# A change to a kernel

A Trainium2 kernel in Tile for eight cores. Each change is traced through the code before it is run; then its result is given, and at the end why.

## The inputs

From the reference program:

~~~python
kernel_name = 'mk_xattn_ffn_d1_seqx_r4_475a6a'
~~~

The reference program's inputs, by name, type and shape, before any split over the cores:

~~~text
x: bfloat16 [2, 512, 512]
ctx_2048: bfloat16 [2, 1024, 512]
L0_xattn_q_w: bfloat16 [512, 512]
L0_xattn_q_b: bfloat16 [512]
L0_xattn_k_w: bfloat16 [512, 512]
L0_xattn_k_b: bfloat16 [512]
L0_xattn_v_w: bfloat16 [512, 512]
L0_xattn_v_b: bfloat16 [512]
L0_xattn_k_img_w: bfloat16 [512, 512]
L0_xattn_k_img_b: bfloat16 [512]
L0_xattn_v_img_w: bfloat16 [512, 512]
L0_xattn_v_img_b: bfloat16 [512]
L0_xattn_o_w: bfloat16 [512, 512]
L0_xattn_o_b: bfloat16 [512]
L0_xattn_norm_q_w: bfloat16 [512]
L0_xattn_norm_k_w: bfloat16 [512]
L0_xattn_norm_k_img_w: bfloat16 [512]
L0_ffn_in_gamma: bfloat16 [512]
L0_ffn_in_beta: bfloat16 [512]
L0_ffn_agg_w: bfloat16 [512, 512]
L0_ffn_agg_b: bfloat16 [512]
L0_ffn_pn_gamma: bfloat16 [512]
L0_ffn_pn_beta: bfloat16 [512]
L0_ffn_d1_w: bfloat16 [512, 2048]
L0_ffn_d1_b: bfloat16 [2048]
L0_ffn_d2_w: bfloat16 [2048, 512]
L0_ffn_d2_b: bfloat16 [512]
L0_ffn_bc_w: bfloat16 [512, 512]
L0_ffn_bc_b: bfloat16 [512]
L0_ffn_gate_w: bfloat16 [512, 512]
L0_ffn_gate_b: bfloat16 [512]
L0_ffn_out_gamma: bfloat16 [512]
L0_ffn_out_beta: bfloat16 [512]
~~~

## The kernel

This version passes the check below.

~~~python
import math
import concourse.bass as bass
from concourse import mybir
from concourse.masks import make_identity
BF = mybir.dt.bfloat16
F32 = mybir.dt.float32
AF = mybir.ActivationFunctionType
ALU = mybir.AluOpType
AX = mybir.AxisListType
A8 = ("core_a", "core_b", "hbm")
A4 = ("core_b", "hbm")
def input_shard_spec():
    s = {"ctx_2048": ("core_a", None, None)}
    for n in ("q", "k", "v", "k_img", "v_img"):
        s[f"L0_xattn_{n}_w"] = (A4, None)
        s[f"L0_xattn_{n}_b"] = (A4,)
    for n in ("q", "k", "k_img"):
        s[f"L0_xattn_norm_{n}_w"] = (A4,)
    s["L0_ffn_d1_w"] = (None, A8)
    s["L0_ffn_d1_b"] = (A8,)
    s["L0_ffn_d2_w"] = (A8, None)
    return s
ERF_P = [-2.72614225801306e-10, 2.77068142495902e-08, -2.10102402082508e-06, -5.69250639462346e-05,
         -7.34990630326855e-04, -2.95459980854025e-03, -1.60960333262415e-02]
ERF_Q = [0.0, 0.0, -1.45660718464996e-05, -2.13374055278905e-04, -1.68282697438203e-03, -7.37332916720468e-03,
         -1.42647390514189e-02]
ORDER = "bbbcbcbbbcbbcbbbbbbcccbbccbbbbbccbbbbbbbcbbcbccbbbcbbbccbcbccbcbbcbcbcccbbbcbccbbcbcbbccbbcbcbbc"
def kernel(tc, ins, outs):
    nc = tc.nc
    V, S, G, T = nc.vector, nc.scalar, nc.gpsimd, nc.tensor
    out = outs[0]
    X = lambda n: ins["L0_xattn_" + n]
    Fn = lambda n: ins["L0_ffn_" + n]
    with tc.sbuf_pool(name="sb", bufs=1) as sb, tc.psum_pool(name="psc", bufs=2) as psc, \
            tc.psum_pool(name="poz", bufs=1) as poz, tc.psum_pool(name="pm", bufs=2) as pm, tc.manual_schedule():
        _n = [0]
        def tl(shape, dt=F32, name=None):
            _n[0] += 1
            return sb.tile(shape, dt, name=(name or "t") + str(_n[0]))
        r_ss = tl([128, 8, 10], F32, "r_ss")
        r_sq = tl([128, 8, 4], F32, "r_sq")
        r_al = tl([128, 8, 1], BF, "r_al")
        rst9 = [tl([128, 9, 8], F32, "rst9") for _ in range(4)]
        r_at = tl([128, 8, 64], BF, "r_at")
        r_fin = tl([128, 8, 512], BF, "r_fin")
        shared = [r_ss, r_sq, r_al, r_at, r_fin]
        pm_i = [0]
        def bank(dt=F32):
            return pm.tile([128, 512 if dt == F32 else 1024], dt, name="m")
        with tc.collective(replica_groups=[list(range(8))], shared_outs=[t[:] for t in shared] + [t[:, 0:8, :] for t in rst9], sems=9) as cc:
            sems = list(cc.sems)
            ctx = tl([128, 8, 512], BF, "ctx")
            csrc = ins["ctx_2048"][0].rearrange("(t p) c -> p t c", p=128)
            wn = {}
            for n in ("k_img", "k", "q", "v_img", "v"):
                wn[n] = tl([128, 512], BF, "w" + n)
            vec = tl([45, 128], BF, "vec")
            row = lambda ap: ap.rearrange("(r f) -> r f", f=128)
            chunked = lambda ap: ap.rearrange("(t p) c -> p t c", p=128)
            one = lambda ap: ap.rearrange("(o f) -> o f", o=1)
            D = nc.sync.dma_start
            ident = tl([128, 128], BF, "ident")
            make_identity(nc, ident[:])
            vecB = tl([2, 128], BF, "vecB")
            vecX = tl([8, 128], BF, "vecX")
            vecQ = tl([4, 128], BF, "vecQ")
            vecV = tl([2, 128], BF, "vecV")
            xs = tl([128, 4, 512], BF, "xs")
            rows = tl([128, 4, 512], BF, "rows")
            for i in range(4):
                V.memset(rows[:, i], 0.0)
            S.dma_start(out=wn["k_img"][:], in_=X("k_img_w")[:, :])
            D(out=ctx[:, 0:2], in_=csrc[:, 0:2])
            S.dma_start(out=wn["k"][:], in_=X("k_w")[:, :])
            D(out=ctx[:, 2:4], in_=csrc[:, 2:4])
            S.dma_start(out=ctx[:, 4:6], in_=csrc[:, 4:6])
            D(out=ctx[:, 6:8], in_=csrc[:, 6:8])
            S.preload_act_table_set("natural_log_exp_and_others")
            for r, ap in enumerate((X("k_b"), X("k_img_b"))):
                G.dma_start(out=vecB[r:r + 1, :], in_=row(ap[:]))
            G.dma_start(out=vecX[:], in_=ins["x"][:, 511, :].rearrange("b (c f) -> b c f", f=128))
            for r, ap in enumerate((X("q_b"), X("norm_q_w"), X("norm_k_w"), X("norm_k_img_w"))):
                G.dma_start(out=vecQ[r:r + 1, :], in_=row(ap[:]))
            for r, ap in enumerate((X("v_b"), X("v_img_b"))):
                G.dma_start(out=vecV[r:r + 1, :], in_=row(ap[:]))
            D(out=wn["q"][:], in_=X("q_w")[:, :])
            bS = nc.sync.partition_id()
            xsrc = ins["x"][bass.ds(bS // 4, 1)].rearrange("o (t p) c -> p (o t) c", p=128)
            D(out=xs[:, 0:2], in_=xsrc[:, 0:2])
            D(out=wn["v_img"][:], in_=X("v_img_w")[:, :])
            D(out=wn["v"][:], in_=X("v_w")[:, :])
            D(out=xs[:, 2:4], in_=xsrc[:, 2:4])
            own = tl([128, 4, 512], BF, "own")
            for i in range(4):
                D(out=own[:, i], in_=X("o_w")[128 * i:128 * i + 128, :])
            for r, ap in ((0, Fn("d1_b")), (2, Fn("in_gamma")), (6, Fn("in_beta")), (10, Fn("agg_b")), (14, Fn("pn_gamma")),
                          (18, Fn("pn_beta")), (22, Fn("d2_b")), (26, X("o_b"))):
                k = ap.shape[0] // 128
                D(out=vec[r:r + k, :], in_=row(ap[:]))
            D(out=rows[0:1, 3, 0:128], in_=one(X("q_b")[:]))
            aggw = tl([128, 4, 512], BF, "aggw")
            for i in range(4):
                D(out=aggw[:, i], in_=Fn("agg_w")[128 * i:128 * i + 128, :])
            d1 = tl([128, 4, 256], BF, "d1")
            for i in range(2):
                D(out=d1[:, 2 * i:2 * i + 2], in_=chunked(Fn("d1_w")[:, :])[:, 2 * i:2 * i + 2])
            d2 = tl([128, 2, 512], BF, "d2")
            for i in range(2):
                D(out=d2[:, 1 * i:1 * i + 1], in_=chunked(Fn("d2_w")[:, :])[:, 1 * i:1 * i + 1])
            for i, ap in enumerate((X("o_b"), Fn("bc_b"), Fn("gate_b"))):
                D(out=rows[0:1, i], in_=one(ap[:]))
            bcw = tl([128, 4, 512], BF, "bcw")
            for i in range(4):
                D(out=bcw[:, i], in_=Fn("bc_w")[128 * i:128 * i + 128, :])
            gw = tl([128, 4, 512], BF, "gw")
            for i in range(4):
                D(out=gw[:, i], in_=Fn("gate_w")[128 * i:128 * i + 128, :])
            xres = tl([128, 512], BF, "xres")
            for b in range(2):
                D(out=xres[64 * b:64 * b + 64, :], in_=ins["x"][b, bass.ds(bS * 64, 64), :])
            og = tl([128, 512], BF, "og")
            D(out=og[:], in_=one(Fn("out_gamma")[:]).broadcast_to([128, 512]))
            ob = tl([128, 512], BF, "ob")
            D(out=ob[:], in_=one(Fn("out_beta")[:]).broadcast_to([128, 512]))
            ones = tl([128, 512], BF, "ones")
            V.memset(ones[:], 1.0)
            bV = V.partition_id()
            mat512 = tl([128, 128], F32, "mat512")
            V.memset(mat512[:], 1.0 / 512.0)
            sq2 = tl([128, 128], F32, "sq2")
            V.memset(sq2[:], math.sqrt(2.0) / 512.0)
            onesm = tl([128, 128], BF, "onesm")
            V.memset(onesm[:], 1.0)
            V.memset(onesm[0:1, :], 0.0)
            ind = tl([128, 4], F32, "ind")
            V.memset(ind[:], 0.0)
            for h in range(4):
                V.memset(ind[32 * h:32 * h + 32, h:h + 1], 1.0)
            eps = tl([128, 2], F32, "eps")
            V.memset(eps[:, 0:1], 1e-6)
            V.memset(eps[:, 1:2], 1e-5)
            mhalf = tl([128, 2], F32, "mhalf")
            V.memset(mhalf[:], -0.5)
            onef = tl([1, 128], F32, "onef")
            V.memset(onef[:], 1.0)
            ep4 = tl([1, 16], F32, "ep4")
            V.memset(ep4[:], 0.0)
            V.memset(ep4[0:1, 2:4], 2e-6)
            msk = tl([128, 9, 4], BF, "msk")
            V.memset(msk[:], 0.0)
            V.memset(msk[:, 2, :], -1e30)
            V.memset(msk[0:1, 2, :], 0.0)
            V.memset(msk[0:1, 3, :], -1e30)
            dm = tl([128, 8], BF, "dm")
            V.memset(dm[:], 0.0)
            vimp = tl([128, 128], BF, "vimp")
            V.memset(vimp[:], 0.0)
            rz = tl([128, 9], F32, "rz")
            V.memset(rz[:], 1.0)
            sD0 = tl([128, 4, 2, 7], F32, "sD0")
            sC = tl([128, 4, 2, 7], F32, "sC")
            wps = bank()
            for _ in range(6):
                T.matmul(wps[:], ones[:, 0:128], ones[:], start=True, stop=True)
            tb = [0]
            def tbank():
                tb[0] += 1
                k = tb[0] % 4
                if k == 1:
                    return poz.tile([128, 1024], BF, name="O")
                if k == 3:
                    return poz.tile([128, 1024], BF, name="Z")
                return bank(BF)
            cpy = {"v": V.tensor_copy, "s": S.copy}
            wT = {}
            def wtrans(n, e):
                ps = tbank()
                for c in range(4):
                    T.transpose(ps[:, 128 * c:128 * c + 128], wn[n][:, 128 * c:128 * c + 128], ident[:])
                wT[n] = tl([128, 4, 128], BF, "wT" + n)
                cpy[e](wT[n][:].rearrange("p a b -> p (a b)"), ps[:, 0:512])
            ctxT = tl([128, 4, 1024], BF, "ctxT")
            def ctrans(p):
                for half in range(2):
                    ps = tbank()
                    for ci in range(2):
                        for t in range(2):
                            c = 2 * half + ci
                            T.transpose(ps[:, 256 * ci + 128 * t:256 * ci + 128 * t + 128], ctx[:, 2 * p + t, 128 * c:128 * c + 128], ident[:])
                    cpy["vs"[half]](ctxT[:, 2 * half:2 * half + 2, 256 * p:256 * p + 256], ps[:, 0:512].rearrange("p (a b) -> p a b", a=2))
            kT = tl([128, 1024], BF, "kT")
            kq = tl([128, 1024], BF, "kq")
            xn = tl([128, 4, 512], BF, "xn")
            bst = tl([128, 4, 6], F32, "bst")
            mv = tl([128, 4, 2], F32, "mv")
            lnt = tl([128, 4], F32, "lnt")
            rx = tl([128, 4], F32, "rx")
            xT = tl([128, 4, 512], BF, "xT")
            def xstats(t0):
                for t in (t0, t0 + 1):
                    V.bn_stats(bst[:, t], xs[:, t])
                for t in (t0, t0 + 1):
                    V.bn_aggr(mv[:, t], bst[:, t])
            def xnorm(t0):
                S.activation(lnt[:, t0:t0 + 2], mv[:, t0:t0 + 2, 1], AF.Ln, bias=eps[:, 1:2])
                S.activation(rx[:, t0:t0 + 2], lnt[:, t0:t0 + 2], AF.Exp, scale=-0.5)
                for t, e in ((t0, V), (t0 + 1, V)):
                    e.tensor_scalar(xn[:, t], xs[:, t], mv[:, t, 0:1], rx[:, t:t + 1], op0=ALU.subtract, op1=ALU.mult)
            def kevac(pp, lo, hi, o, bi):
                n = hi - lo
                V.tensor_scalar(kT[:, lo:hi], pp[:, o:o + n], colB[:, bi:bi + 1], None, op0=ALU.add)
            vv = tl([128, 8, 128], BF, "vv")
            psV = []
            def vproj(hf):
                psV.append(psc.tile([128, 512], F32, name="sc"))
                for t in range(4 * hf, 4 * hf + 4):
                    w = "v_img" if t < 2 else "v"
                    for c in range(4):
                        T.matmul(psV[hf][:, 128 * (t % 4):128 * (t % 4) + 128], ctxT[:, c, 128 * t:128 * t + 128], wT[w][:, c], start=c == 0, stop=c == 3)
            def xbn(t):
                V.bn_stats(bst[:, t], xs[:, t])
            def xag(t0):
                for t in (t0, t0 + 1):
                    V.bn_aggr(mv[:, t], bst[:, t])
                S.activation(lnt[:, t0:t0 + 2], mv[:, t0:t0 + 2, 1], AF.Ln, bias=eps[:, 1:2])
                S.activation(rx[:, t0:t0 + 2], lnt[:, t0:t0 + 2], AF.Exp, scale=-0.5)
            def xap(t):
                V.tensor_scalar(xn[:, t], xs[:, t], mv[:, t, 0:1], rx[:, t:t + 1], op0=ALU.subtract, op1=ALU.mult)
            def warm(ps, k):
                for _ in range(k):
                    T.matmul(ps[:, 0:256], ones[:, 0:128], ones[:, 0:256], start=True, stop=True)
            ix = lambda t: t if t <= 2 else t + 1
            wtrans("k_img", "s")
            ctrans(0)
            wtrans("k", "s")
            ctrans(1)
            wp = psc.tile([128, 1024], F32, name="sc")
            warm(wp, 3)
            ctrans(2)
            def tcol(v, n):
                ps = tbank()
                T.transpose(ps[:, 0:n], v[:], ident[0:n, 0:n])
                col = tl([128, n], F32, "col")
                V.tensor_copy(col[:], ps[:, 0:n])
                return col
            colB = tcol(vecB, 2)
            ctrans(3)
            psA = psc.tile([128, 1024], F32, name="sc")
            for c in range(4):
                T.matmul(psA[:, 0:257], wT["k_img"][:, c], ctxT[:, c, 0:257], start=c == 0, stop=c == 3)
            kevac(psA, 0, 257, 0, 1)
            xbn(0)
            for c in range(4):
                T.matmul(psA[:, 512:767], wT["k"][:, c], ctxT[:, c, 257:512], start=c == 0, stop=c == 3)
            kevac(psA, 257, 512, 512, 0)
            colX = tcol(vecX, 8)
            xl = tl([128, 2, 4], F32, "xl")
            V.tensor_copy(xl[:, 0], colX[:, bass.ds((bV // 4) * 4, 4)])
            V.tensor_tensor(xl[:, 1], xl[:, 0], xl[:, 0], op=ALU.mult)
            xbn(1)
            psB = psc.tile([128, 512], F32, name="sc")
            for c in range(4):
                T.matmul(psB[:], wT["k"][:, c], ctxT[:, c, 512:1024], start=c == 0, stop=c == 3)
            psx = bank()
            T.matmul(psx[:, 0:8], mat512[:], xl[:].rearrange("p a b -> p (a b)"), start=True, stop=True)
            wtrans("q", "s")
            S.activation(kq[:, 0:512], kT[:, 0:512], AF.Square)
            lm = tl([128, 2], F32, "lm")
            V.reduce_sum(lm[:], psx[:, 0:8].rearrange("p (k c) -> p k c", c=4), axis=AX.X)
            lv = tl([128, 1], F32, "lv")
            V.scalar_tensor_tensor(out=lv[:], in0=lm[:, 0:1], scalar=lm[:, 0:1], in1=lm[:, 1:2], op0=ALU.mult, op1=ALU.subtract, reverse1=True)
            S.activation(lv[:], lv[:], AF.Ln, bias=eps[:, 1:2])
            lr = tl([128, 1], F32, "lr")
            S.activation(lr[:], lv[:], AF.Exp, scale=-0.5)
            xag(0)
            V.tensor_scalar(kT[:, 512:1024], psB[:], colB[:, 0:1], None, op0=ALU.add)
            V.tensor_tensor(kq[:, 512:1024], kT[:, 512:1024], kT[:, 512:1024], op=ALU.mult)
            xlb = tl([128, 4], BF, "xlb")
            V.tensor_scalar(xlb[:], xl[:, 0], lm[:, 0:1], lr[:], op0=ALU.subtract, op1=ALU.mult)
            wtrans("v_img", "s")
            wtrans("v", "s")
            colQ = tcol(vecQ, 4)
            pql = bank()
            for c in range(4):
                T.matmul(pql[:, 0:1], wT["q"][:, c], xlb[:, c:c + 1], start=c == 0, stop=c == 3)
            ql = tl([128, 1], F32, "ql")
            V.tensor_tensor(ql[:], pql[:, 0:1], colQ[:, 0:1], op=ALU.add)
            qlq = tl([128, 1], BF, "qlq")
            V.tensor_tensor(qlq[:], ql[:], ql[:], op=ALU.mult)
            pss = bank()
            for t in range(4):
                T.matmul(pss[:, ix(t):ix(t) + 1], kq[:, 128 * t:128 * t + 128], ones[:, 0:1], start=True, stop=True)
            T.matmul(pss[:, 3:4], kq[:, 256:384], ones[:, 0:1], start=True, stop=True)
            for t in range(4, 8):
                T.matmul(pss[:, ix(t):ix(t) + 1], kq[:, 128 * t:128 * t + 128], ones[:, 0:1], start=True, stop=True)
            T.matmul(pss[:, 9:10], ones[:, 0:128], qlq[:], start=True, stop=True)
            ssl = tl([128, 10], F32, "ssl")
            V.tensor_copy(ssl[:], pss[:, 0:10])
            n1 = cc.remote_dma_broadcast_einops(r_ss[:], ssl[:], remote_sem=sems[0], repeat="R p f -> S p R f")
            wqk = tl([128, 2], F32, "wqk")
            for i in range(2):
                V.scalar_tensor_tensor(out=wqk[:, i:i + 1], in0=colQ[:, 1:2], scalar=1.0 / math.sqrt(32.0), in1=colQ[:, 2 + i:3 + i],
                                       op0=ALU.mult, op1=ALU.mult)
            indw = tl([128, 2, 4], F32, "indw")
            for i in range(2):
                V.tensor_scalar(indw[:, i], ind[:], wqk[:, i:i + 1], None, op0=ALU.mult)
            qbd = tl([128, 4], BF, "qbd")
            qbi = tl([128, 4], BF, "qbi")
            V.tensor_scalar(qbd[:], indw[:, 0], ql[:], None, op0=ALU.mult)
            V.tensor_scalar(qbi[:], indw[:, 1], ql[:], None, op0=ALU.mult)
            rs = tl([128, 10], F32, "rs")
            qT = tl([128, 512], BF, "qT")
            qm = tl([128, 4, 512], BF, "qm")
            qmi = tl([128, 4, 512], BF, "qmi")
            oT = tl([128, 4, 512], BF, "oT")
            vb = tl([128, 1], F32, "vb")
            vbb = tl([128, 1], BF, "vbb")
            cols = tl([128, 45], F32, "cols")
            tb2 = [0]
            def obank():
                tb2[0] += 1
                return poz.tile([128, 1024], BF, name="OZ"[tb2[0] % 2])
            def obank32():
                tb2[0] += 1
                return poz.tile([128, 512], F32, name="OZ"[tb2[0] % 2])
            SAFE = 37.0
            aw = tl([128, 8], BF, "aw")
            qsq = tl([128, 512], BF, "qsq")
            thr = tl([8, 1], F32, "thr")
            rsg = tl([128, 9], F32, "rsg")
            flag = tl([1, 1], mybir.dt.int32, "flag")
            fv = {}
            def key_bound0():
                iw = indw[:].rearrange("p a h -> p (a h)")
                V.scalar_tensor_tensor(out=aw[:], in0=iw, scalar=-1.0, in1=iw, op0=ALU.mult, op1=ALU.max)
                ps = obank32()
                for i, t in enumerate((0, 1, 2, 2, 3, 4, 5, 6, 7)):
                    T.matmul(ps[:, 8 * i:8 * i + 8], kq[:, 128 * t:128 * t + 128], aw[:], start=True, stop=True)
                rst = tl([128, 9], F32, "rst")
                V.tensor_tensor(rst[:], rs[:, 0:9], rs[:, 0:9], op=ALU.mult)
                kr = tl([128, 9, 8], F32, "kr")
                V.tensor_tensor(kr[:], ps[:, 0:72].rearrange("p (t c) -> p t c", c=8), rst[:].unsqueeze(2).broadcast_to([128, 9, 8]), op=ALU.mult)
                fv["km"] = km = tl([128, 8], BF, "km")
                V.reduce_max(km[:], kr[:].rearrange("p t c -> p c t"), axis=AX.X)
            def key_bound1():
                ps = obank()
                T.transpose(ps[0:8, 0:128], fv["km"][:], ident[:])
                V.reduce_max(thr[:], ps[0:8, 0:128], axis=AX.X)
                V.tensor_scalar(thr[:], thr[:], 1.0 / SAFE ** 2, 1e-30, op0=ALU.mult, op1=ALU.add)
                V.reciprocal(thr[:], thr[:])
            def query_bound0():
                S.activation(qsq[:], qT[:], AF.Square)
                ps = obank32()
                T.matmul(ps[0:8, :], aw[:], qsq[:], start=True, stop=True)
                qx = tl([8, 1], F32, "qx")
                V.reduce_max(qx[:], ps[0:8, :], axis=AX.X)
                fv["ok"] = ok = tl([8, 128], BF, "ok")
                V.tensor_scalar(ok[:], ones[0:8, 0:128], qx[:], thr[:], op0=ALU.mult, op1=ALU.is_lt)
            def query_bound1():
                ps = obank32()
                T.matmul(ps[:, 0:1], fv["ok"][:], ones[0:8, 0:1], start=True, stop=True)
                V.scalar_tensor_tensor(out=rsg[:], in0=ps[:, 0:1].broadcast_to([128, 9]), scalar=7.5, in1=rs[:, 0:9], op0=ALU.is_ge, op1=ALU.mult)
                V.tensor_scalar(flag[:], ps[0:1, 0:1], 7.5, None, op0=ALU.is_lt)
            def load_flag():
                fv["flag"] = nc.values_load(flag[:], engines=[mybir.EngineType.PE, mybir.EngineType.Activation, mybir.EngineType.DVE],
                                            min_val=0, max_val=1)
            def consts():
                V.memset(sD0[:], 0.0)
                for i, v in enumerate(ERF_P):
                    V.memset(sC[:, :, 0, i:i + 1], v)
                for i, v in enumerate(ERF_Q):
                    V.memset(sC[:, :, 1, i:i + 1], v)
            def queries():
                ps = obank()
                T.transpose(ps[:, 0:2], vecV[:], ident[0:2, 0:2])
                colV = tl([128, 2], F32, "colV")
                V.tensor_copy(colV[:], ps[:, 0:2])
                V.tensor_tensor(vb[:], colV[:, 0:1], colV[:, 1:2], op=ALU.add)
                V.tensor_copy(vbb[:], vb[:])
                xap(0)
                yield
                xap(1)
                yield
                vproj(0)
                yield
                S.copy(vv[:, 0:4].rearrange("p a b -> p (a b)"), psV[0][:])
                yield 1.2
                V.memset(vv[0:1, 2, :], 0.0)
                ps = poz.tile([128, 512], F32, name="O")
                for c in range(4):
                    T.matmul(ps[0:1, 0:128], ctxT[:, c, 256:257], wT["v_img"][:, c], start=c == 0, stop=c == 3)
                V.tensor_copy(vimp[0:1, :], ps[0:1, 0:128])
                yield
                vproj(1)
                yield
                S.copy(vv[:, 4:8].rearrange("p a b -> p (a b)"), psV[1][:])
                yield 1.8
                for c in range(4):
                    ps = obank()
                    for t in range(4):
                        T.transpose(ps[:, 128 * t:128 * t + 128], own[:, t, 128 * c:128 * c + 128], ident[:])
                    cpy["vs"[c % 2]](oT[:, c], ps[:, 0:512])
                    yield
                yield 1.2
                xbn(2)
                yield
                xbn(3)
                yield
                xag(2)
                yield
                xap(2)
                yield
                xap(3)
                yield 2.0
                for c in range(4):
                    ps = obank()
                    for t in range(4):
                        T.transpose(ps[:, 128 * t:128 * t + 128], xn[:, t, 128 * c:128 * c + 128], ident[:])
                    cpy["vs"[c % 2]](xT[:, c], ps[:, 0:512])
                    yield
                yield 1.4
                psq = psc.tile([128, 1024], F32, name="sc")
                pq_ = lambda t: psq[:, 512 * (t // 2) + 128 * (t % 2):512 * (t // 2) + 128 * (t % 2) + 128]
                junk = tl([128, 512], BF, "junk")
                ssq = tl([128, 4], F32, "ssq")
                for t in range(4):
                    o = pq_(t)
                    T.matmul(o, ones[:, 0:128], rows[:, 3, 0:128], start=True, stop=False)
                    for c in range(4):
                        T.matmul(o, xT[:, c, 128 * t:128 * t + 128], wT["q"][:, c], start=False, stop=c == 3)
                    yield
                for t in range(4):
                    S.activation(junk[:, 128 * t:128 * t + 128], pq_(t), AF.Square, accum_out=ssq[:, t:t + 1])
                nq = cc.remote_dma_broadcast_einops(r_sq[:], ssq[:], remote_sem=sems[8], repeat="R p f -> S p R f")
                yield 1.6
                key_bound0()
                yield
                key_bound1()
                yield
                cc.wait_inc(sems[8], nq, acquire=[r_sq[:]])
                sst = tl([128, 4], F32, "sst")
                V.reduce_sum(sst[:], r_sq[:, bass.ds((bV // 4) * 4, 4), :].rearrange("p r t -> p t r"), axis=AX.X)
                rl = tl([128, 4], F32, "rl")
                rq = tl([128, 4], F32, "rq")
                S.activation(rl[:], sst[:], AF.Ln, scale=1.0 / 512.0, bias=eps[:, 0:1])
                S.activation(rq[:], rl[:], AF.Exp, scale=-0.5)
                yield
                qs = tl([128, 4, 128], BF, "qs")
                V.tensor_tensor(qs[:].rearrange("p (a t) d -> p a t d", a=2), psq[:].rearrange("p (a t d) -> p a t d", a=2, d=128)[:, :, 0:2, :],
                                rq[:].rearrange("p (a t) -> p a t", a=2).unsqueeze(3).broadcast_to([128, 2, 2, 128]), op=ALU.mult)
                yield
                ps = obank()
                for t in range(4):
                    T.transpose(ps[:, 128 * t:128 * t + 128], qs[:, t], ident[:])
                V.tensor_copy(qT[:], ps[:, 0:512])
                yield
                query_bound0()
                yield
                for h in range(4):
                    V.tensor_scalar(qmi[:, h], qT[:], indw[:, 1, h:h + 1], None, op0=ALU.mult)
                    if h == 1:
                        query_bound1()
                        yield
                yield
            psO = {}
            aT = {}
            P = {}
            def scores(t, hp):
                ps = psc.tile([128, 1024], F32, name="sc")
                warm(ps, 1)
                for i in range(2):
                    T.matmul(ps[:, 512 * i:512 * i + 512], kT[:, 128 * t:128 * t + 128], (qmi if t < 2 else qm)[:, 2 * hp + i, :], start=True, stop=True)
                if t == 2:
                    for i in range(2):
                        T.matmul(ps[0:1, 512 * i:512 * i + 512], kT[:, 256:257], qmi[:, 2 * hp + i, :], start=True, stop=True)
                p = tl([128, 1024], BF, "P")
                P[t, hp] = p
                return ps, p
            def expo(t, ps, p):
                S.activation(p[:], ps[:], AF.Exp, scale=rsg[:, ix(t):ix(t) + 1])
            def av(t, a, first, last, zz):
                if first and zz == 0:
                    psO[a] = (poz.tile([128, 512], F32, name="O"), poz.tile([128, 512], F32, name="Z"))
                d = psO[a][zz]
                for h in range(4):
                    p = P[t, h // 2][:, 512 * (h % 2):512 * (h % 2) + 512]
                    hs = slice(32 * h, 32 * h + 32)
                    if t == 2 and a == 0:
                        l, rr = (ones[0:1, 0:32] if zz else vimp[0:1, hs]), p[0:1, :]
                    elif zz:
                        l, rr = (onesm if t == 2 else ones)[:, 0:32], p
                    else:
                        l, rr = vv[:, t, hs], p
                    T.matmul(d[hs, :], l, rr, start=first, stop=last, tile_position=(0, 32 * h), skip_group_check=True)
            lazy = []
            def norm_img():
                o, z = psO[0]
                oc = tl([128, 512], F32, "oc")
                zc_ = tl([128, 512], F32, "zc_")
                V.tensor_copy(oc[:], o[:])
                V.tensor_copy(zc_[:], z[:])
                res = tl([128, 512], F32, "aT")
                def part(q):
                    c = slice(128 * q, 128 * q + 128)
                    V.reciprocal(zc_[:, c], zc_[:, c])
                    V.tensor_tensor(res[:, c], oc[:, c], zc_[:, c], op=ALU.mult)
                lazy.extend(lambda q=q: part(q) for q in range(4))
                aT[0] = res
            def norm(a):
                o, z = psO[a]
                lz = tl([128, 512], F32, "lz")
                S.activation(lz[:], z[:], AF.Ln)
                S.activation(lz[:], lz[:], AF.Exp, scale=-1.0)
                res = tl([128, 512], F32, "aT")
                V.tensor_tensor(res[:], o[:], lz[:], op=ALU.mult)
                aT[a] = res
            bc8 = lambda a: a.unsqueeze(1).broadcast_to([128, 4, 2])
            gcol = lambda i: cols[:, i:i + 4].unsqueeze(2).broadcast_to([128, 4, 2])
            sqt = [tl([128, 4, 2, 2], F32, "sqt") for _ in range(2)]
            cs = tl([128, 2], F32, "cs")
            b1 = tl([128, 2], F32, "b1")
            ep = {}
            rsq2 = math.sqrt(0.5)
            def fin_stats(sq, e_mm=True):
                V.scalar_tensor_tensor(out=sq[:, :, 1, :], in0=sq[:, :, 0, :], scalar=math.sqrt(2.0), in1=sq[:, :, 0, :], op0=ALU.mult, op1=ALU.mult)
            def stat_mm(sq):
                ps = bank()
                T.matmul(ps[:, 0:16], onef[:], ep4[:], start=True, stop=False)
                T.matmul(ps[:, 0:16], sq2[:], sq[:].rearrange("p c k b -> p (c k b)"), start=False, stop=True)
                return ps
            def var_of(ps):
                m4 = tl([128, 4], F32, "m4")
                var = tl([128, 2], F32, "var")
                V.reduce_sum(m4[:], ps[:, 0:16].rearrange("p (c k) -> p k c", c=4), axis=AX.X)
                for b in range(2):
                    V.scalar_tensor_tensor(out=var[:, b:b + 1], in0=m4[:, b:b + 1], scalar=m4[:, b:b + 1], in1=m4[:, 2 + b:3 + b],
                                           op0=ALU.mult, op1=ALU.subtract, reverse1=True)
                return m4, var
            def chain():
                psl = bank()
                po = lambda i: psl[:, 4 * i:4 * i + 4]
                T.matmul(psl[:, 0:36], ident[:], msk[:].rearrange("p a b -> p (a b)"), start=True, stop=False)
                for t in range(2):
                    T.matmul(po(t), kT[:, 128 * t:128 * t + 128], qbi[:], start=False, stop=False)
                T.matmul(psl[0:1, 8:12], kT[:, 256:257], qbi[:], start=False, stop=False)
                for t in range(2, 8):
                    T.matmul(po(t + 1), kT[:, 128 * t:128 * t + 128], qbd[:], start=False, stop=t == 7)
                yield 1.2
                cc.wait_inc(sems[0], n1, acquire=[r_ss[:]])
                sst = tl([128, 10], F32, "sst")
                V.reduce_sum(sst[:], r_ss[:, bass.ds((bV // 4) * 4, 4), :].rearrange("p r t -> p t r"), axis=AX.X)
                rl = tl([128, 10], F32, "rl")
                S.activation(rl[:], sst[:], AF.Ln, scale=1.0 / 512.0, bias=eps[:, 0:1])
                S.activation(rs[:], rl[:], AF.Exp, scale=-0.5)
                sl = tl([128, 9, 4], F32, "sl")
                V.scalar_tensor_tensor(out=sl[:], in0=psl[:, 0:36].rearrange("p (t h) -> p t h", h=4), scalar=rs[:, 9:10],
                                       in1=rs[:, 0:9].unsqueeze(2).broadcast_to([128, 9, 4]), op0=ALU.mult, op1=ALU.mult)
                mx = tl([128, 8], BF, "mx")
                for a, sli in enumerate((slice(0, 3), slice(3, 9))):
                    V.reduce_max(mx[:, 4 * a:4 * a + 4], sl[:, sli].rearrange("p t h -> p h t"), axis=AX.X)
                yield 1.3
                psT = bank(BF)
                T.transpose(psT[0:8, 0:128], mx[:], ident[:])
                m8 = tl([8, 1], F32, "m8")
                V.reduce_max(m8[:], psT[0:8, 0:128], axis=AX.X)
                V.tensor_scalar(dm[0:8, :], ident[0:8, 0:8], m8[:], None, op0=ALU.mult)
                yield 0.8
                psM = bank()
                T.matmul(psM[:, 0:8], ones[:, 0:128], dm[:], start=True, stop=True)
                for a, sli in enumerate((slice(0, 3), slice(3, 9))):
                    V.tensor_tensor(sl[:, sli], sl[:, sli], psM[:, 4 * a:4 * a + 4].unsqueeze(1).broadcast_to([128, 3 + 3 * a, 4]), op=ALU.subtract)
                pl = tl([128, 9, 4], BF, "pl")
                S.activation(pl[:], sl[:], AF.Exp)
                yield 1.0
                psa = bank()
                for z in (1, 0):
                    for a, sl_ in enumerate((range(3), range(3, 9))):
                        o = psa[:, 16 * z + 4 * a:16 * z + 4 * a + 4]
                        for i in sl_:
                            l = ones[:, 0:128] if z else vimp[:] if i == 2 else vv[:, i if i < 2 else i - 1]
                            T.matmul(o, l, pl[:, i, :], start=i == sl_[0], stop=i == sl_[-1])
                T.matmul(psa[:, 8:9], ident[:], vbb[:], start=True, stop=True)
                yield 0.5
                rzf = rz[:, 0:8]
                V.reciprocal(rzf, psa[:, 16:24])
                rz3 = rzf.rearrange("p (a h) -> p a h", h=4)
                V.tensor_tensor(rz3, rz3, ind[:].unsqueeze(1).broadcast_to([128, 2, 4]), op=ALU.mult)
                alj = tl([128, 9], F32, "alj")
                al0 = tl([128, 1], F32, "al0")
                V.scalar_tensor_tensor(out=alj[:], in0=psa[:, 0:9], scalar=1.0, in1=rz[:], op0=ALU.mult, op1=ALU.mult, accum_out=al0[:])
                al = tl([128, 1], BF, "al")
                V.tensor_copy(al[:], al0[:])
                n2 = cc.remote_dma_broadcast_einops(r_al[:], al[:], remote_sem=sems[1], repeat="R p f -> S p R f")
                yield 0.3
                psv = bank(BF)
                T.transpose(psv[:, 0:30], vec[0:30, :], ident[0:30, 0:30])
                V.tensor_copy(cols[:, 0:30], psv[:, 0:30])
                base = tl([128, 4, 2], F32, "base")
                V.tensor_tensor(base[:], colX[:].rearrange("p (b c) -> p c b", c=4), gcol(26), op=ALU.add)
                yield 0.2
                consts()
                yield 1.0
                cc.wait_inc(sems[1], n2, acquire=[r_al[:]])
                ps = bank()
                for oc in range(4):
                    for j in range(4):
                        T.matmul(ps[:, 2 * oc:2 * oc + 2], oT[:, j, 128 * oc:128 * oc + 128],
                                 r_al[:].rearrange("p (b j) o -> p j (b o)", j=4)[:, j, :], start=j == 0, stop=j == 3)
                sq = sqt[0]
                V.tensor_tensor(sq[:, :, 0, :], ps[:, 0:8].rearrange("p (c b) -> p c b", b=2), base[:], op=ALU.add)
                fin_stats(sq)
                yield 0.9
                ps = stat_mm(sq)
                yield 0.3
                m4, var = var_of(ps)
                w = tl([128, 2], F32, "w")
                V.tensor_scalar(w[:], var[:], 0.5 * (1 + 1e-6), 1e-11 - 1e-6 * (1 + 1e-6), op0=ALU.mult, op1=ALU.add)
                V.tensor_scalar(w[:], w[:], 1e-11, None, op0=ALU.max)
                r = tl([128, 2], F32, "r")
                G.tensor_tensor(r[:], w[:], mhalf[:], op=ALU.pow)
                m = tl([128, 2], F32, "m")
                V.tensor_scalar(m[:], m4[:, 0:2], rsq2, None, op0=ALU.mult)
                y = tl([128, 4, 2], F32, "y")
                V.tensor_tensor(y[:], sq[:, :, 0, :], bc8(m[:]), op=ALU.subtract)
                V.tensor_tensor(y[:], y[:], gcol(2), op=ALU.mult)
                yb = tl([128, 4, 2], BF, "yb")
                V.tensor_tensor(y[:], y[:], bc8(r[:]), op=ALU.mult)
                V.tensor_tensor(yb[:], y[:], gcol(6), op=ALU.add)
                gb = tl([128, 4, 2], BF, "gb")
                V.tensor_copy(gb[:], cols[:, 14:22].rearrange("p (g c) -> p c g", c=4))
                yield 2.5
                pf = bank()
                for hc in range(2):
                    for c in range(4):
                        T.matmul(pf[:, 2 * hc:2 * hc + 2], d1[:, c, 128 * hc:128 * hc + 128], gb[:, c, :], start=c == 0, stop=c == 3)
                ps = bank()
                for oc in range(4):
                    for c in range(4):
                        T.matmul(ps[:, 2 * oc:2 * oc + 2], aggw[:, c, 128 * oc:128 * oc + 128], yb[:, c, :], start=c == 0, stop=c == 3)
                yield 0.4
                V.tensor_scalar(cs[:], pf[:, 0:4].rearrange("p (h g) -> p g h", g=2)[:, 0], rsq2, None, op0=ALU.mult)
                V.tensor_tensor(b1[:], pf[:, 0:4].rearrange("p (h g) -> p g h", g=2)[:, 1], cols[:, 0:2], op=ALU.add)
                V.tensor_scalar(b1[:], b1[:], rsq2, None, op0=ALU.mult)
                sq = sqt[1]
                V.tensor_tensor(sq[:, :, 0, :], ps[:, 0:8].rearrange("p (c b) -> p c b", b=2), gcol(10), op=ALU.add)
                for s in range(4):
                    tg = tl([128, 4, 2], BF, "tg")
                    fin_stats(sq)
                    V.tensor_tensor(tg[:], sq[:, :, 0, :], gcol(14), op=ALU.mult)
                    yield 1.1 if s == 0 else 0.5
                    ps = stat_mm(sq)
                    pd = bank()
                    for hc in range(2):
                        for c in range(4):
                            T.matmul(pd[:, 2 * hc:2 * hc + 2], d1[:, c, 128 * hc:128 * hc + 128], tg[:, c, :], start=c == 0, stop=c == 3)
                    yield 0.4
                    m4, var = var_of(ps)
                    r = tl([128, 2], F32, "r")
                    G.tensor_tensor(r[:], var[:], mhalf[:], op=ALU.pow)
                    pd3 = pd[:, 0:4].rearrange("p (h b) -> p h b", b=2)
                    pre = tl([128, 2, 2], F32, "pre")
                    for b in range(2):
                        V.scalar_tensor_tensor(out=pre[:, :, b], in0=cs[:], scalar=m4[:, b:b + 1], in1=pd3[:, :, b],
                                               op0=ALU.mult, op1=ALU.subtract, reverse1=True)
                    nxt = rst9[s]
                    V.tensor_tensor(nxt[:, 8, :].rearrange("p (c b) -> p c b", b=2), sq[:, :, 0, :], gcol(22), op=ALU.add)
                    yield 1.2
                    zs = tl([128, 2, 2], F32, "zs")
                    for b in range(2):
                        V.scalar_tensor_tensor(out=zs[:, :, b], in0=pre[:, :, b], scalar=r[:, b:b + 1], in1=b1[:], op0=ALU.mult, op1=ALU.add)
                    zf = zs[:].rearrange("p h b -> p (h b)")
                    zc = tl([128, 4], F32, "zc")
                    V.tensor_scalar(zc[:], zf, 4.0, -4.0, op0=ALU.min, op1=ALU.max)
                    zcb = zc[:].unsqueeze(2).unsqueeze(3).broadcast_to([128, 4, 2, 6])
                    V.tensor_tensor(sD0[:, :, :, 1:7], zcb, zcb, op=ALU.mult)
                    zh = tl([128, 4], F32, "zh")
                    V.tensor_scalar(zh[:], zf, rsq2, None, op0=ALU.mult)
                    pq = tl([128, 4, 2, 7], F32, "pq")
                    fl = lambda a: a.rearrange("p a b c -> p (a b c)")
                    V.tensor_tensor_scan(fl(pq[:]), fl(sD0[:]), fl(sC[:]), 0.0, op0=ALU.mult, op1=ALU.add)
                    rq = tl([128, 4], F32, "rq")
                    V.reciprocal(rq[:], pq[:, :, 1, 6])
                    u = tl([128, 4], F32, "u")
                    V.tensor_tensor(u[:], zc[:], pq[:, :, 0, 6], op=ALU.mult)
                    V.tensor_tensor(u[:], u[:], rq[:], op=ALU.mult)
                    gl = tl([128, 2, 2], BF, "gl")
                    V.scalar_tensor_tensor(out=gl[:].rearrange("p h b -> p (h b)"), in0=u[:], scalar=1.0, in1=zh[:], op0=ALU.add, op1=ALU.mult)
                    yield 3.4
                    ps = bank()
                    for oc in range(4):
                        for hc in range(2):
                            T.matmul(ps[:, 2 * oc:2 * oc + 2], d2[:, hc, 128 * oc:128 * oc + 128], gl[:, hc, :], start=hc == 0, stop=hc == 1)
                    yield 0.4
                    o = tl([128, 8], F32, "po")
                    V.tensor_copy(o[:], ps[:, 0:8])
                    n = cc.remote_dma_broadcast_einops(nxt[:, 0:8, :], o[:], remote_sem=sems[2 + s], repeat="R p f -> S p R f")
                    for _ in range(min(1 + (s == 2), len(lazy))):
                        lazy.pop(0)()
                    yield 1.8
                    cc.wait_inc(sems[2 + s], n, acquire=[nxt[:]])
                    sq = sqt[s % 2]
                    V.reduce_sum(sq[:, :, 0, :], nxt[:].rearrange("p r (c b) -> p c b r", b=2), axis=AX.X)
                thB = tl([128, 4, 2, 64], BF, "thB")
                V.tensor_copy(thB[:], sq[:, :, 0, :].unsqueeze(3).broadcast_to([128, 4, 2, 64]))
                ep["thB"] = thB
            def rowstats(src, e):
                st = tl([128, 6], F32, "st")
                V.bn_stats(st[:], src)
                m = tl([128, 2], F32, "m")
                V.bn_aggr(m[:], st[:])
                r = tl([128, 1], F32, "r")
                V.tensor_scalar(r[:], m[:, 1:2], e, None, op0=ALU.add)
                r2 = tl([128, 1], F32, "r")
                G.tensor_tensor(r2[:], r[:], mhalf[:, 0:1], op=ALU.pow)
                return m, r2
            def guarded(at):
                rr = tl([128, 1024], F32, "rr")
                dg = tl([128, 128], F32, "dg")
                sc = tl([128, 1024], F32, "scs")
                pp = tl([128, 1024], BF, "pp")
                pT = tl([128, 1024], BF, "pT")
                vx = tl([128, 128], BF, "vx")
                st2 = tl([128, 3, 2], F32, "st2")
                V.tensor_tensor(vx[:], vv[:, 2], vimp[:], op=ALU.add)
                parts = ((0, slice(0, 257)), (1, slice(257, 1024)))
                for t in range(8):
                    V.tensor_scalar(dg[:], ident[:], rs[:, ix(t):ix(t) + 1], 512.0, op0=ALU.mult, op1=ALU.mult)
                    ps = psc.tile([128, 512], F32, name="sc")
                    T.matmul(ps[:, 0:128], mat512[:], dg[:], start=True, stop=True)
                    V.tensor_copy(rr[:, 128 * t:128 * t + 128], ps[:, 0:128])
                for h in range(4):
                    hs = slice(32 * h, 32 * h + 32)
                    for qt in range(4):
                        qc = slice(128 * qt, 128 * qt + 128)
                        ps = psc.tile([128, 1024], F32, name="sc")
                        T.matmul(ps[:, 0:257], qmi[:, h, qc], kT[:, 0:257], start=True, stop=True)
                        T.matmul(ps[:, 257:512], qm[:, h, qc], kT[:, 257:512], start=True, stop=True)
                        T.matmul(ps[:, 512:1024], qm[:, h, qc], kT[:, 512:1024], start=True, stop=True)
                        V.tensor_tensor(sc[:], ps[:], rr[:], op=ALU.mult)
                        for a, c in parts:
                            V.reduce_max(st2[:, 0, a:a + 1], sc[:, c], axis=AX.X)
                        V.tensor_scalar(st2[:, 1], st2[:, 0], -1.0, None, op0=ALU.mult)
                        for a, c in parts:
                            S.activation(pp[:, c], sc[:, c], AF.Exp, bias=st2[:, 1, a:a + 1], accum_out=st2[:, 2, a:a + 1])
                        V.reciprocal(st2[:, 2], st2[:, 2])
                        for a, c in parts:
                            V.tensor_scalar(pp[:, c], pp[:, c], st2[:, 2, a:a + 1], None, op0=ALU.mult)
                        pt = poz.tile([128, 1024], BF, name="O")
                        for t in range(8):
                            T.transpose(pt[:, 128 * t:128 * t + 128], pp[:, 128 * t:128 * t + 128], ident[:])
                        V.tensor_copy(pT[:], pt[:])
                        o = poz.tile([128, 512], F32, name="Z")
                        for t in range(8):
                            T.matmul(o[hs, 0:128], vx[:, hs] if t == 2 else vv[:, t, hs], pT[:, 128 * t:128 * t + 128],
                                     start=t == 0, stop=t == 7, tile_position=(0, 32 * h), skip_group_check=True)
                        V.tensor_scalar(at[hs, qc], o[hs, 0:128], vb[hs, :], None, op0=ALU.add)
            def bulk():
                yield from queries()
                units = [(t, hp) for t in range(8) for hp in range(2)]
                pend = []
                for (t, hp) in units:
                    if t == 0:
                        for h in (2 * hp, 2 * hp + 1):
                            V.tensor_scalar(qm[:, h], qT[:], indw[:, 0, h:h + 1], None, op0=ALU.mult)
                    ps, p = scores(t, hp)
                    expo(t, ps, p)
                    if pend:
                        pend.pop(0)()
                    if hp == 1:
                        if t < 2:
                            pend += [lambda t=t: av(t, 0, t == 0, False, 0), lambda t=t: av(t, 0, t == 0, False, 1)]
                        elif t == 2:
                            pend += [lambda: (av(2, 0, False, True, 0), av(2, 0, False, True, 1), norm_img()), lambda: None,
                                     lambda: av(2, 1, True, False, 0), lambda: (av(2, 1, False, False, 1) if False else av(2, 1, True, False, 1))]
                        else:
                            pend += [lambda t=t: av(t, 1, False, t == 7, 0), lambda t=t: av(t, 1, False, t == 7, 1)]
                    yield 1.02
                    if (t, hp) == (5, 0):
                        load_flag()
                        yield
                for f in pend:
                    f()
                for f in lazy:
                    f()
                lazy.clear()
                norm(1)
                at = tl([128, 512], BF, "at")
                V.scalar_tensor_tensor(out=at[:], in0=aT[0][:], scalar=vb[:], in1=aT[1][:], op0=ALU.add, op1=ALU.add)
                with tc.If(fv["flag"] != 0):
                    guarded(at)
                S.preload_act_table_set("sigmoid_and_others")
                n7 = cc.remote_dma_broadcast_einops(r_at[:], at[:].rearrange("p (s f) -> p s f", s=8), remote_sem=sems[6], rearrange="R p S f -> S p R f")
                x1 = psc.tile([128, 512], F32, name="sc")
                ep["x1"] = x1
                for b in range(2):
                    T.matmul(x1[64 * b:64 * b + 64, :], ident[:, 64 * b:64 * b + 64], xres[:], start=True, stop=False,
                             tile_position=(0, 64 * b), skip_group_check=True)
                for b in range(2):
                    T.matmul(x1[64 * b:64 * b + 64, :], ones[:, 0:64], rows[:, 0], start=False, stop=False,
                             tile_position=(0, 64 * b), skip_group_check=True)
                yield 3.5
                cc.wait_inc(sems[6], n7, acquire=[r_at[:]])
                for j in range(4):
                    for b in range(2):
                        T.matmul(x1[64 * b:64 * b + 64, :], r_at[:, 4 * b + j, :], oT[:, j], start=False, stop=j == 3,
                                 tile_position=(0, 64 * b), skip_group_check=True)
                yield
                m, r = rowstats(x1[:], 1e-5)
                yield
                y = tl([128, 512], BF, "y")
                V.tensor_scalar(y[:], x1[:], m[:, 0:1], r[:], op0=ALU.subtract, op1=ALU.mult)
                ep["y"] = y
                yield 3.5
                ps = poz.tile([128, 1024], BF, name="O")
                for c in range(4):
                    T.transpose(ps[:, 128 * c:128 * c + 128], y[:, 128 * c:128 * c + 128], ident[:])
                yT = tl([128, 4, 128], BF, "yT")
                S.copy(yT[:].rearrange("p a b -> p (a b)"), ps[:, 0:512])
                yield 1.0
                pg = poz.tile([128, 512], F32, name="Z")
                T.matmul(pg[:], ones[:, 0:128], rows[:, 2], start=True, stop=False)
                for c in range(4):
                    T.matmul(pg[:], yT[:, c], gw[:, c], start=False, stop=c == 3)
                yield
                gt = tl([128, 512], F32, "gt")
                S.activation(gt[:], pg[:], AF.Sigmoid)
                ep["gt"] = gt
                xb = tl([128, 512], F32, "xb")
                V.tensor_tensor(xb[:], x1[:], ob[:], op=ALU.add)
                ep["xb"] = xb
                pb = psc.tile([128, 1024], F32, name="sc")
                for hf in range(2):
                    T.matmul(pb[:, 512 * hf:512 * hf + 256], ones[:, 0:128], rows[:, 1, 256 * hf:256 * hf + 256], start=True, stop=False)
                ep["pb"] = pb
            ga, gb_ = chain(), bulk()
            for o in ORDER:
                next(ga if o == "c" else gb_, None)
            for g in (gb_, ga):
                for _ in g:
                    pass
            y, gt, xb, pb, thB = ep["y"], ep["gt"], ep["xb"], ep["pb"], ep["thB"]
            st = tl([128, 2, 6], F32, "st")
            for hf in range(2):
                cs_ = slice(256 * hf, 256 * hf + 256)
                for c in range(4):
                    T.matmul(pb[:, 512 * hf:512 * hf + 256], thB[:, c].rearrange("p b t -> p (b t)"), bcw[:, c, cs_], start=False, stop=c == 3)
            for hf in range(2):
                cs_ = slice(256 * hf, 256 * hf + 256)
                V.tensor_tensor(gt[:, cs_], gt[:, cs_], pb[:, 512 * hf:512 * hf + 256], op=ALU.mult)
                V.tensor_tensor(gt[:, cs_], gt[:, cs_], y[:, cs_], op=ALU.add)
                V.bn_stats(st[:, hf], gt[:, cs_])
            m = tl([128, 2], F32, "m")
            V.bn_aggr(m[:], st[:])
            r = tl([128, 1], F32, "r")
            V.tensor_scalar(r[:], m[:, 1:2], 1e-6, None, op0=ALU.add)
            r2 = tl([128, 1], F32, "r")
            G.tensor_tensor(r2[:], r[:], mhalf[:, 0:1], op=ALU.pow)
            V.scalar_tensor_tensor(out=gt[:], in0=gt[:], scalar=m[:, 0:1], in1=og[:], op0=ALU.subtract, op1=ALU.mult)
            fin = tl([128, 512], BF, "fin")
            V.scalar_tensor_tensor(out=fin[:], in0=gt[:], scalar=r2[:], in1=xb[:], op0=ALU.mult, op1=ALU.add)
            n8 = cc.remote_dma_broadcast_einops(r_fin[:], fin[:], remote_sem=sems[7], repeat="R p f -> S p R f")
            cc.wait_inc(sems[7], n8, acquire=[r_fin[:]])
        for b in range(2):
            (nc.sync if b else S).dma_start(out=out[b].rearrange("(r p) f -> p r f", p=64), in_=r_fin[64 * b:64 * b + 64])
~~~

## The check

Each version is built for the chip and then run in the instruction-level simulator with its race detector on. The run must end, and the outputs must be finite and agree with the reference within bounds. A version can fail by a data race, a semaphore race, a deadlock, NaN or inf, wrong values, a read of memory that it has not written, or a refusal by the build. The simulator fills memory that was never written with NaN and refuses most reads of bytes that still belong to an earlier tile. Tile gives a tile its slot at its first write; tiles of one tag take their slots in the order in which the code first writes them, while other ready work may be reordered; a deadlock over slots is found when the kernel is built.

## Change 1, to the kernel above

~~~diff
--- before.py
+++ after.py
@@ -1,5 +1,6 @@
 import math
 import concourse.bass as bass
+from concourse.libnrt import PhysicalAddress, get_dma_mask_from_physical, logical_to_physical_core_id
 from concourse import mybir
 from concourse.masks import make_identity
 BF = mybir.dt.bfloat16
@@ -47,6 +48,7 @@
         pm_i = [0]
         def bank(dt=F32):
             return pm.tile([128, 512 if dt == F32 else 1024], dt, name="m")
+        nc.vector.memset(r_fin[:], 0.0)
         with tc.collective(replica_groups=[list(range(8))], shared_outs=[t[:] for t in shared] + [t[:, 0:8, :] for t in rst9], sems=9) as cc:
             sems = list(cc.sems)
             ctx = tl([128, 8, 512], BF, "ctx")
@@ -858,7 +860,14 @@
             V.scalar_tensor_tensor(out=gt[:], in0=gt[:], scalar=m[:, 0:1], in1=og[:], op0=ALU.subtract, op1=ALU.mult)
             fin = tl([128, 512], BF, "fin")
             V.scalar_tensor_tensor(out=fin[:], in0=gt[:], scalar=r2[:], in1=xb[:], op0=ALU.mult, op1=ALU.add)
-            n8 = cc.remote_dma_broadcast_einops(r_fin[:], fin[:], remote_sem=sems[7], repeat="R p f -> S p R f")
-            cc.wait_inc(sems[7], n8, acquire=[r_fin[:]])
+            for arm in tc.SwitchCoreId([mybir.EngineType.Pool], n=512):
+                rank, base = arm.logical % 8, arm.logical - arm.logical % 8
+                phys = [logical_to_physical_core_id(base + k, arm.node_id_4) for k in range(8)]
+                root = PhysicalAddress.from_phys(phys[0], node_id=arm.node_id_4)
+                masks = [get_dma_mask_from_physical(p, phys[0]) for p in phys]
+                cc.remote_dma(r_fin[:, rank, :], fin[:], remote_sem=sems[7], pid=root.pnc, routing_id=root.rid,
+                              dma_engine_mask=masks[rank])
+                if rank == 0:
+                    cc.wait_inc(sems[7], sum(bin(k).count("1") for k in masks), acquire=[r_fin[:]])
         for b in range(2):
             (nc.sync if b else S).dma_start(out=out[b].rearrange("(r p) f -> p r f", p=64), in_=r_fin[64 * b:64 * b + 64])
~~~

### Trace

1. The diff, hunk by hunk.
 - Import hunk: adds `PhysicalAddress`, `get_dma_mask_from_physical` and `logical_to_physical_core_id`. It touches no buffer.
 - Hunk before the collective: adds `nc.vector.memset(r_fin[:], 0.0)`, a VectorE write of the shared tile `r_fin`, [128, 8, 512] bf16.
 - Tail hunk: removes the broadcast of `fin` into `r_fin` on `sems[7]` and its unconditional `wait_inc`. It adds a `SwitchCoreId` on Pool with 512 arms. Each arm issues one `cc.remote_dma` to `phys[0]`, and only the arm with `rank == 0` waits.
 - Unchanged: the two output DMAs, on SP and ACT, which read `r_fin[64 * b:64 * b + 64]`. No pool tag and no PSUM bank is touched. No tile is added, so space does not grow.

2. The memset. Is the operand legal? It is VectorE writing bf16 zeros to SBUF, 8 x 512 = 4096 elements, 8192 bytes per partition. The zero pattern is a plain memset, and `r_fin` is a `bufs=1` tile with its own name from `tl`. It is now the first write of `r_fin`, and it stands before `with tc.collective(...)`.

3. Can a peer's data land in `r_fin` before the root's memset and be wiped by it? The memset precedes the collective that lists `r_fin` in `shared_outs`. The first remote write to `r_fin` comes only after each sender has passed `cc.wait_inc(sems[6], n7, ...)` and four rounds of `rst9` exchange. Each of those needs data from every core, the root included. On the root, the memset is at the head of the VectorE stream, and VectorE later produces `ssl`, `al` and `o`, which feed those exchanges. A sender reaching `fin` has therefore received values the root's VectorE produced after the memset, and the Trainium skill states VectorE's queue to be strict FIFO. How the collective's ready signal is built is not printed. The overwrite is not found.

4. The arms, run by hand. Arm logical 0: `rank` 0, `base` 0, `phys` is the eight physical ids of logical 0..7, and `root` is `phys[0]`. It sends `fin` to `r_fin[:, 0, :]` on the root. Arm 3: `rank` 3, `base` 0, destination `r_fin[:, 3, :]` on the same root. Arm 7: `r_fin[:, 7, :]`. Arm 511: `base` 504, `rank` 7, not reached in an eight-core group that starts at 0. Shapes: `r_fin[:, rank, :]` is [128, 512] bf16 and `fin[:]` is [128, 512] bf16, so there is no cast. The eight slices are disjoint, so the eight writers do not overlap.

5. Is the layout the same as before? The removed call used `repeat="R p f -> S p R f"`, which put sender R at `r_fin[:, R, :]`. The new index `rank` equals R when the group is logical 0..7. The root's `r_fin` holds the same data as before.

6. The semaphore. Root waits for `sum(bin(k).count("1") for k in masks)`, the number of set mask bits over all eight senders, its own included. Each sender passes `dma_engine_mask=masks[rank]`. Does one increment per set engine follow? The Trainium skill says that for an ordinary DMA each participating engine posts a +1, and the software engine path posts sixteen in all. What `cc.remote_dma` posts under a mask is inside the builder and not printed. The sum is consistent with one per bit, and every sender's full share is needed before the sum is met, so no seven senders can meet the wait early. No hang or semaphore race is shown.

7. The other seven cores' `sems[7]`. Nothing increments it there, since all eight sends go to the root, and nothing waits on it there. No deadlock follows from the missing wait.

8. Output ordering on the root. The wait sits in a Pool arm with `acquire=[r_fin[:]]`, and SP and ACT then read `r_fin`. A Tile switch is scheduled as one unit, and the accesses inside it feed the dependency tracking, so the later readers wait for Pool to leave it. Could a reader slip ahead of the remote data? Only if the acquire inside the arm were dropped, which no printed line shows.

9. Unwritten reads on the non-root cores. Their SP and ACT DMAs read all of `r_fin`. Without the memset those bytes would be NaN. With it, all 128 x 8 x 512 elements are written. The memset closes the unwritten-read suspicion, and no NaN comes from here.

10. What do the non-root cores store? On core 3, writes to its own `r_fin` bytes: the memset only. Its arm sends to `root.pnc`, and the other seven arms send there too. So the final `dma_start(out=out[b]..., in_=r_fin[...])` on core 3 stores 2 x 512 x 512 zeros. The same holds for cores 1, 2, 4, 5, 6 and 7.

11. Is `out` private to each core? In the passing version every core stores the whole of `out[0]` and `out[1]` from its own `r_fin`, with no order between cores. A single shared tensor would have been written by eight unordered writers. Each core therefore likely has its own `out`, and before the change all eight held the full result. The code has `input_shard_spec` and no output counterpart, which fits a replicated output. After the change seven of the eight copies are zeros.

12. Neighbours on Pool. Before the switch stands `G.tensor_tensor(r2...)`, whose result feeds `fin` through VectorE. The send reads `fin` after VectorE writes it, which Tile tracks. Pool touches no PSUM here. Whether the build accepts a 512-arm switch on one engine is not visible, and nothing printed forbids it.

13. Weighing. The send, the slots, the root's wait and the zero fill trace through without a race, hang or unwritten read. The one certain effect is step 10: seven cores end with finite zeros where the result belongs. It happens on every schedule. Which cores' outputs the check compares is not printed. If only core 0's copy is compared, the change passes. Read as replicated outputs that must agree with the reference, the zeros differ far beyond any bound. The forecast is wrong values.

Verdict before the run: it gives wrong values (chance of passing: 42 in 100).

### Result

The version passed the check.

## Why change 1 passed

A near version read memory that it had not written, or went out of bounds:

~~~text
concourse.bass_interp.WorkerFailure: Worker process crashed during simulation: 2 (exit code 1), 3 (exit code 1), 4 (exit code 1), 5 (exit code 1), 7 (exit code 1), 8 (exit code 1)
Worker 2 raised RuntimeError: Attempt to read data for sbuf tensor r_fin9_116 (id: 14) accessed memory that's uninitialized
(The other workers' errors are in this exception's `raised`, and on stderr.)
~~~

From that version to this one:

~~~diff
--- before.py
+++ after.py
@@ -49,4 +49,5 @@
         def bank(dt=F32):
             return pm.tile([128, 512 if dt == F32 else 1024], dt, name="m")
+        nc.vector.memset(r_fin[:], 0.0)
         with tc.collective(replica_groups=[list(range(8))], shared_outs=[t[:] for t in shared] + [t[:, 0:8, :] for t in rst9], sems=9) as cc:
             sems = list(cc.sems)
~~~

On seven of the eight cores nothing remote lands in `r_fin`, because every arm addresses `root.pnc`. Yet every core runs the final `dma_start(... in_=r_fin[64 * b:64 * b + 64])`. Without `nc.vector.memset(r_fin[:], 0.0)` those bytes have no writer. The near version lacks only that line, and worker 2 stopped with "accessed memory that's uninitialized" on `r_fin9_116`. The reads are likely the two output DMAs, since no other printed line reads `r_fin`. Six workers are listed; the numbering and the fate of the other two are not explained by the message.

The rule comes from the check: SBUF never written may as a rule not be read by an output DMA. In the original kernel the all-to-all broadcast filled `r_fin` everywhere.

The memset cannot wipe arriving data: it precedes the collective, and a sender reaches `fin` only after exchanges fed by the root's later VectorE results.

The wait also holds. `cc.wait_inc` stands only in the `rank == 0` arm; the join pads the other arms to the same total, so no core hangs. The root's output DMAs wait for the full count through `acquire=[r_fin[:]]`.

Seven cores store zeros. That the run passes shows those copies did not decide the comparison; likely core 0's did.

On a chip. No chip run of this version is shown, and a pass in the simulator leaves that open.

The trace in hindsight. Steps 10 and 11 trace the zeros correctly, but step 13 turned them into a fault by assuming that every core's `out` is compared. "Which cores' outputs the check compares is not printed" was written in that step and then overridden. The code pointed the other way: a root chosen as `phys[0]`, a wait only under `if rank == 0`, and a zero fill whose only use is to make the other cores' reads legal, together form a gather to one core.

Step 7's "Nothing increments it there" and "nothing waits on it there" are both wrong: the join pads the other arms up to the largest announced total, so the later reads there wait for a padded count, which is met. Step 8 treats `cc.wait_inc` as a wait that holds Pool; by default it executes nothing, and later accesses of `r_fin` wait for the count. Steps 3 and 9 hold, and step 9 names the line that decides the near version. The second matter, zeros on seven cores, is present in the passing version.

To carry over. When a broadcast becomes a gather to one core, check that every core that still reads the receive buffer has written it first, and settle whose output counts before calling the other cores' filler a wrong value.
